# A change to a kernel

A Trainium2 kernel in raw Bass. Each change is traced through the code before it is run; then its result is given, and at the end why.

## The inputs

From the reference program:

~~~python
kernel_name = 'mk_xattn_ffn_d1_seqx_r4_1a51a3'
~~~

The reference program's inputs, by name, type and shape:

~~~text
x: float32 [4, 512, 512]
ctx_2048: float32 [4, 512, 512]
L0_xattn_Wh: float32 [4, 128, 128]
L0_xattn_wg_w: float32 [512, 512]
L0_xattn_wo_w: float32 [512, 512]
L0_xattn_gn_gamma: float32 [512]
L0_xattn_gn_beta: float32 [512]
L0_ffn_Wg: float32 [16, 512]
L0_ffn_W1: float32 [16, 352, 512]
L0_ffn_W3: float32 [16, 352, 512]
L0_ffn_W2: float32 [16, 512, 352]
L0_ffn_Ws1: float32 [704, 512]
L0_ffn_Ws3: float32 [704, 512]
L0_ffn_Ws2: float32 [512, 704]
~~~

## The kernel

This version passes the check below. Parts that the changes do not touch are left out, as marked.

~~~python
from contextlib import ExitStack
import concourse.bass as bass
from concourse import mybir
ALU = mybir.AluOpType
ACT = mybir.ActivationFunctionType
F32 = mybir.dt.float32
F32R = mybir.dt.float32r
BF16 = mybir.dt.bfloat16
I32 = mybir.dt.int32
U32 = mybir.dt.uint32
AX = mybir.AxisListType.X
P = 128
B, S, D = 4, 512, 512
H, HD = 4, 128
KT = D // P
ST = S // P
Q = 32
NQ = P // Q
TOK = B * S
NT = TOK // P
E, G, TOPG, TOPK = 16, 4, 2, 4
EG = E // G
INTER = 352
IC = 3
N_SHARED = 2
XR = 4
XG = 4
GR = 4
NW = E + N_SHARED
W13 = KT * 2 * INTER
WCOL = W13 + IC * D
NR = TOK * TOPK // P + E
NRP = NR + 4
PIECE = 2 * WCOL // NT
LN_EPS, GN_EPS = 1e-5, 1e-3
SENTINEL = -9.0
LAG, PACE = 3, 5
C_ID, C_UP, C_ONE = 0, 128, 256
C_IOTA, C_CAP, C_LT, C_LG, C_TILE, C_KDEC = 384, 400, 416, 672, 688, 768
C_EPS = 784
C_ALL = 786
HC_W, HC_WT = TOK, TOK + HD
HCOL = TOK + 2 * HD
AT_OFF = [0, 512, 896, 1152]
AT_COL = 1280
def pipeline(eng, tiles, parts, ramp=2, ring=2, each_pass=None):
    most = max(a for a, _ in parts)
    least = min(a for a, _ in parts)
    lo = min(max(0, ramp - least), tiles)
    hi = max(lo, tiles - max(0, most))
    hi -= (hi - lo) % ring
    def peeled(s):
        for ahead, fn in parts:
            t = s + ahead
            if 0 <= t < tiles:
                fn(t, t % ring, t // ring)
    for s in range(-max(0, most), lo):
        peeled(s)
    with eng.Fori(0, (hi - lo) // ring) as j:
        if each_pass:
            each_pass(j)
        for u in range(ring):
            for ahead, fn in parts:
                t = lo + u + ahead
                fn(ring * j + t, t % ring, j + t // ring)
    for s in range(hi, tiles - min(0, least)):
        peeled(s)
def stream(eng, phases, aheads, ring, ramp=2):
    most, least = max(aheads), min(aheads)
    starts = [sum(ph[0] for ph in phases[:i]) for i in range(len(phases) + 1)]
    def peeled(s):
        for i, ahead in enumerate(aheads):
            for p, (tiles, looped, fns, each_pass) in enumerate(phases):
                t = s + ahead - starts[p]
                if 0 <= t < tiles and fns[i]:
                    fns[i](t, t % ring, t // ring)
    at = -max(0, most)
    for p, (tiles, looped, fns, each_pass) in enumerate(phases):
        lo = starts[p] + min(max(0, ramp - least), tiles)
        hi = max(lo, starts[p] + tiles - max(0, most))
        hi = hi - (hi - lo) % ring if looped else lo
        while at < lo:
            peeled(at)
            at += 1
        if hi > lo:
            with eng.Fori(0, (hi - lo) // ring) as j:
                if each_pass:
                    each_pass(j)
                for u in range(ring):
                    for i, ahead in enumerate(aheads):
                        t = lo - starts[p] + u + ahead
                        if fns[i]:
                            fns[i](ring * j + t, t % ring, j + t // ring)
            at = hi
    while at < starts[-1] - min(0, least):
        peeled(at)
        at += 1
def xattn_moe(nc, x, heads, wg, wo, gn, wr, wexp, tables, qdecay, out):
    outer = ExitStack()
    with outer:
        def psum(name, shape, dt):
            return outer.enter_context(nc.psum_tensor(name, shape, dt))
        def sem(name):
            return outer.enter_context(nc.semaphore(name))
        def keep(name, shape, dt):
            return outer.enter_context(nc.sbuf_tensor(name, shape, dt))
# ... lines 107 to 115 left out
        with ExitStack() as front:
            wg_hi = front.enter_context(nc.sbuf_tensor("wg_hi", [P, KT, D], F32R))
            wg_lo = front.enter_context(nc.sbuf_tensor("wg_lo", [P, KT, D], F32R))
        with ExitStack() as early:
            def sb1(name, shape, dt):
                return early.enter_context(nc.sbuf_tensor(name, shape, dt))
# ... lines 122 to 135 left out
        with ExitStack() as front:
            xn_hi = front.enter_context(nc.sbuf_tensor("xn_hi", [P, 2, KT, P], F32R))
            xn_lo = front.enter_context(nc.sbuf_tensor("xn_lo", [P, 2, KT, P], F32R))
        with ExitStack() as mid:
            def sb2(name, shape, dt):
                return mid.enter_context(nc.sbuf_tensor(name, shape, dt))
# ... lines 142 to 157 left out
        def sb3(name, shape, dt):
            return keep(name, shape, dt)
        xg = sb3("xg", [P, XG, D], F32)
        xhi = sb3("xhi", [P, 2, KT * P], F32R)
        xlo = sb3("xlo", [P, 2, KT * P], F32R)
# ... lines 163 to 184 left out
        pick = sb3("pick", [P, NT, TOPK * E], F32)
        slotf = sb3("slotf", [P, NT * TOPK], F32)
        sloti = sb3("sloti", [P, NT * TOPK], I32)
        ecmp = sb3("ecmp", [1, NR, E], F32)
        tabf = sb3("tabf", [1, NRP + E], F32)
        order = sb3("order", [1, NRP + E], I32)
        packf = sb3("packf", [1, NR // XG], F32)
        packed = sb3("packed", [1, NR // XG], I32)
        ps = psum("ps", [P, 8, 512], F32)
        gate_d = nc.dram_tensor("gate_d", [TOK, D], F32, kind="Internal").ap()
        xn_d = nc.dram_tensor("xn_d", [TOK, D], F32, kind="Internal").ap()
        xslot_d = nc.dram_tensor("xslot_d", [NR * P, D], F32, kind="Internal").ap()
        yslot_d = nc.dram_tensor("yslot_d", [NR * P, D], F32, kind="Internal").ap()
        qdec_loaded = sem("qdec_loaded")
        c_loaded, w1_loaded, w3_loaded = sem("c_loaded"), sem("w1_loaded"), sem("w3_loaded")
        x_loaded = [sem(f"x_loaded{r}") for r in range(XR)]
        cbf_ready, zero_ready, zeroed = sem("cbf_ready"), sem("zero_ready"), sem("zeroed")
        s1_stats, s1_aggr, s1_std, s1_rstd, s1_xn = (sem(f"s1_{n}") for n in ("stats", "aggr", "std", "rstd", "xn"))
        s1_tr = sem("s1_tr")
        s1_xT, s1_xlo, s1_xnT = sem("s1_xT"), sem("s1_xlo"), sem("s1_xnT")
# ... lines 205 to 210 left out
        s_mm, s_abs, at_max, at_ready, o_mm, o_ready = (sem(n) for n in ("s_mm", "s_abs", "at_max", "at_ready", "o_mm", "o_ready"))
        sum_c, sum_w, sum_mm, sum_ready = (sem(n) for n in ("sum_c", "sum_w", "sum_mm", "sum_ready"))
        o_stats, o_aggr, o_std, o_rstd = (sem(n) for n in ("o_stats", "o_aggr", "o_std", "o_rstd"))
        gate_loaded = [sem(f"gate_loaded{p}") for p in range(2)]
        x3_loaded = [sem(f"x3_loaded{p}") for p in range(2)]
        o_normed, o_gamma, o_beta, gated = (sem(n) for n in ("o_normed", "o_gamma", "o_beta", "gated"))
        a_tr, a_xT, a_mm = (sem(n) for n in ("a_tr", "a_xT", "a_mm"))
        x1_ready, l_stats, l_aggr, l_std, l_rstd, xn_ready = (sem(n) for n in ("x1_ready", "l_stats", "l_aggr", "l_std", "l_rstd", "xn_ready"))
        b_tr, b_xT, r_mm, r_ready = (sem(n) for n in ("b_tr", "b_xT", "r_mm", "r_ready"))
        xn_stored = [sem(f"xn_stored{p}") for p in range(2)]
        rt, rt_exp, rt_sel, rt_mm, rt_slots, rt_done = (sem(n) for n in ("rt", "rt_exp", "rt_sel", "rt_mm", "rt_slots", "rt_done"))
        raw_loaded = [sem(f"raw_loaded{p}") for p in range(2)]
        first_hi, first_lo, w_hi = (sem(n) for n in ("first_hi", "first_lo", "w_hi"))
        w13_ready, w2_ready = sem("w13_ready"), sem("w2_ready")
        xg_loaded = [sem(f"xg_loaded{r}") for r in range(XG)]
        x_tr = sem("x_tr")
        x_hi, x_lo = sem("x_hi"), sem("x_lo")
        mm1 = sem("mm1")
        silu, h_ready, h_tr, h_hi, h_lo, h_pad = (sem(n) for n in ("silu", "h_ready", "h_tr", "h_hi", "h_lo", "h_pad"))
        mm2 = sem("mm2")
        y_out = sem("y_out")
        y_stored = [sem(f"y_stored{p}") for p in range(2)]
        scat_loaded = [sem(f"scat_loaded{r}") for r in range(XR)]
        scattered = [sem(f"scattered{r}") for r in range(XR)]
# ... lines 235 to 238 left out
        def hold(eng, sem, value):
            if type(value) is not int:
                value = eng.snap(eng.to_reg(value))
            eng.wait_ge(c_loaded, 16)
            eng.wait_ge(sem, value)
        def rows(dram, t):
            return dram[bass.ds(t * P, P), :]
        @block.sync
        def _(sp):
            sp.dma_start(xq[:, 0, :], rows(x, 0)).then_inc(x_loaded[0], 16)
            sp.dma_start(const[:, :], tables).then_inc(c_loaded, 16)
            sp.dma_start(xq[:, 1, :], rows(x, 1)).then_inc(x_loaded[1], 16)
            sp.dma_start(wg_sb[:, :, :], wg.rearrange("(k p) n -> p k n", p=P)).then_inc(w1_loaded, 16)
            def load_x(t, r, turn):
                if type(t) is int and t < 2:
                    return
                sp.wait_ge(s1_tr, t + 1)
                sp.dma_start(xq[:, r, :], rows(x, t)).then_inc(x_loaded[r], 16)
            def store_gate(t, r, turn):
                p = r % 2
                sp.wait_ge(s1_gate, 2 + t + 1)
                sp.dma_start(rows(gate_d, t), gate_out[:, p, :]).then_inc(gate_stored[p], 16)
            pipeline(sp, NT, [(3, load_x), (-1, store_gate)], ring=XR)
            sp.dma_start(wo_sb[:, :, :], wo.rearrange("(k p) n -> p k n", p=P)).then_inc(w3_loaded, 16)
# ... lines 263 to 268 left out
            for p in range(2):
                sp.wait_ge(gate_stored[p], 16 * (NT // 2))
            def load_gate(t, p, half):
                if type(t) is not int or t >= 2:
                    sp.wait_ge(a_tr, t - 1)
                sp.dma_start(gin[:, p, :], rows(gate_d, t)).then_inc(gate_loaded[p], 16)
            def load_x3(t, p, half):
                if type(t) is not int or t >= 2:
                    sp.wait_ge(x1_ready, t - 1)
                sp.dma_start(xin[:, p, :], rows(x, t)).then_inc(x3_loaded[p], 16)
            def store_xn(t, p, half):
                sp.wait_ge(xn_ready, t + 1)
                sp.dma_start(rows(xn_d, t), xr[:, p, :]).then_inc(xn_stored[p], 16)
            def load_tile(base, src):
                def fn(t, r, turn):
                    sp.wait_ge(x_tr, base + t + 1)
                    blocks = rows(src, t).rearrange("(c i) (q n) -> i q c n", i=Q, q=NQ)
                    for q in range(NQ):
                        sp.dma_start(xg[q * Q:(q + 1) * Q, r, :].rearrange("i (c n) -> i c n", c=NQ),
                                     blocks[:, q, :, :]).then_inc(xg_loaded[r], 16)
                return fn
            def first_tiles(t, p, half):
                if type(t) is int and t == NT - 2:
                    sp.wait_ge(gated, XG)
                    for r in range(XG):
                        sp.wait_ge(xn_stored[r % 2], 16 * (r // 2 + 1))
                        load_tile(0, xn_d)(r, r, 0)
            pipeline(sp, NT, [(2, load_gate), (-1, store_xn), (1, load_x3), (0, first_tiles)])
            for p in range(2):
                sp.wait_ge(xn_stored[p], 16 * (NT // 2))
            sp.wait_ge(r_ready, NT)
            def next_tile(t, r, turn):
                if type(t) is not int or t >= XG:
                    load_tile(0, xn_d)(t, r, turn)
            def store_y(t, r, turn):
                p = r % 2
                sp.wait_ge(y_out, 2 + NT + t + 1)
                sp.dma_start(rows(yslot_d, t), ysb[:, p, :]).then_inc(y_stored[p], 16)
            def store_out(t, r, turn):
                sp.wait_ge(y_out, 2 + NT + NR + t + 1)
                sp.wait_ge(comb, TOPK * (t + 1))
                sp.dma_start(rows(out, t), x1[:, t, :]).then_inc(out_stored[r % 2], 16)
            def load_scat(t, r, turn):
                if type(t) is not int or t >= XR:
                    sp.wait_ge(scattered[r], 16 * TOPK * turn)
                sp.dma_start(scat[:, r, :], rows(xn_d, t)).then_inc(scat_loaded[r], 16)
            pipeline(sp, NT, [(XG, next_tile), (-2, load_scat)], ring=XG)
            for r in range(XR):
                sp.wait_ge(scattered[r], 16 * TOPK * (NT // XR))
            stream(sp, [(NR, True, (load_tile(NT, xslot_d), store_y, None), None),
                        (NT, False, (load_tile(NT + NR, xn_d), None, store_out), None)], (XG, -1, -3), XG)
            for p in range(2):
                sp.wait_ge(out_stored[p], 16 * (NT // 2))
        @block.gpsimd
        def _(pool):
            def load_head(h):
                if h >= 2:
                    pool.wait_ge(s_mm, ST * (h - 1))
                pool.dma_start(head_in[:, h % 2, :], heads[h, :, :]).then_inc(head_loaded[h % 2], 16)
            pool.memset(zero[:, :], 0.0).then_inc(zero_ready, 1)
# ... lines 329 to 335 left out
            for p in range(2):
                pool.dma_start(raw[:, p, :], wexp[p, :, :]).then_inc(raw_loaded[p], 16)
            def diagonals(h, p, half):
                for j in range(ST):
# ... lines 340 to 347 left out
            def split(o, p, half, before):
# ... lines 349 to 352 left out
                hold(pool, w_hi, 2 * o - 3)
                pool.tensor_tensor(wlo[:, p, up], raw[:, p, up], whi[:, p, up].bitcast(F32), ALU.subtract).then_inc(w13_ready, 1)
                hold(pool, mm2, before)
                pool.tensor_copy(whi[:, p, down], raw[:, p, down]).then_inc(w_hi, 1)
                hold(pool, w_hi, 2 * o - 2)
                pool.tensor_tensor(wlo[:, p, down], raw[:, p, down], whi[:, p, down].bitcast(F32), ALU.subtract).then_inc(w2_ready, 1)
            def next_raw(o, p):
                hold(pool, w13_ready, o + 1)
                hold(pool, w2_ready, o + 1)
                pool.dma_start(raw[:, p, :], wexp[bass.ds(o + 2, 1), :, :].rearrange("a p n -> p (a n)")).then_inc(raw_loaded[p], 16)
            def affine(t, p, half):
                hold(pool, o_normed, t + 1)
                pool.tensor_tensor(o_sb[:, bass.ds(t, 1), :], o_sb[:, bass.ds(t, 1), :], gn_sb[:, 0:1, :], ALU.mult).then_inc(o_gamma, 1)
                hold(pool, o_gamma, t + 1)
                pool.tensor_tensor(o_sb[:, bass.ds(t, 1), :], o_sb[:, bass.ds(t, 1), :], gn_sb[:, 1:2, :], ALU.add).then_inc(o_beta, 1)
            pool.wait_ge(w3_loaded, 48)
            pipeline(pool, NT, [(0, affine)], ramp=0)
            for o in range(2):
                pool.wait_ge(first_lo, NT)
                pool.dma_start(raw[:, o, :], wexp[o + 2, :, :]).then_inc(raw_loaded[o], 16)
            pool.wait_ge(rt_slots, 1)
            pool.wait_ge(zeroed, 16 * (NR // 8))
            for t in range(NT):
                pool.wait_ge(scat_loaded[t % XR], 16 * (t // XR + 1))
# ... lines 377 to 381 left out
            def tiles_through(o):
                return pool.value_load(order[0:1, bass.ds(o + NRP - 2, 1)], min_val=NT, max_val=NT + NR)
            def set_and_next(o, p, half):
                split(o + 2, p, half + 1, tiles_through(o + 2))
                next_raw(o + 2, p)
# ... lines 387 to 389 left out
            for p in range(2):
                pool.wait_ge(y_stored[p], 16 * (NR // 2))
            pool.wait_ge(w2_ready, NW)
            for t in range(NT):
                if t >= GR:
                    pool.wait_ge(comb, TOPK * (t - GR + 1))
                for k in range(TOPK):
                    pool.indirect_dma_start(
                        out=gath[:, t % GR, k, :], out_offset=None, in_=yslot_d,
                        in_offset=bass.IndirectOffsetOnAxis(ap=sloti[:, t * TOPK + k:t * TOPK + k + 1], axis=0)).then_inc(gathered[t % GR], 16)
        @block.scalar
        def _(act):
# ... lines 402 to 406 left out
            def wg_split():
                act.wait_ge(w1_loaded, 16)
                for k in range(KT):
                    act.activation(wg_hi[:, k, :], wg_sb[:, k, :], ACT.Copy).then_inc(wg_high, 1)
            def std_1(t, p, half):
                act.wait_ge(s1_aggr, t + 1)
                act.activation(sd1[:, p, 0:1], mv1[:, p, 1:2], ACT.Sqrt, bias=const[:, C_EPS:C_EPS + 1]).then_inc(s1_std, 1)
            def evac_1(t, p, half):
                act.wait_ge(s1_tr, XR + t + 1)
                act.wait_ge(s1_mm, t + 1)
                act.activation(xn_hi[:, p, :, :], ps[:, p, :], ACT.Copy).then_inc(s1_xT, 1)
            def keep_1(t, p, half):
                act.wait_ge(s1_xlo, t + 1)
                act.activation(xnT[:, :, bass.ds(t * P, P)], ps[:, p, :].rearrange("p (k n) -> p k n", k=KT), ACT.Copy).then_inc(s1_xnT, 1)
            def relu_1(t, p, half):
                act.wait_ge(s1_mm, 2 + t + 1)
                if type(t) is not int or t >= 2:
                    act.wait_ge(gate_stored[p], 16 * half)
                act.activation(gate_out[:, p, :], ps[:, 2 + p, :], ACT.Relu).then_inc(s1_gate, 1)
            def wg_first(t, p, half):
                if type(t) is int and t == 1:
                    wg_split()
            pipeline(act, NT, [(2, std_1), (2, wg_first), (0, evac_1), (-1, relu_1), (0, keep_1)])
            def head(h, p, half):
                act.wait_ge(o_mm, ST * h)
                for tt in range(ST):
                    act.wait_ge(v_mm, ST * h + tt + 1)
                    act.activation(v_sb[:, tt, :], ps[:, (1 + tt) % 2, :], ACT.Copy).then_inc(v_ready, 1)
                act.wait_ge(sum_mm, h + 1)
                act.wait_ge(o_ready, ST * h)
                act.activation(v_sum, ps[:, 1, :], ACT.Copy).then_inc(sum_ready, 1)
                for j in range(ST):
                    act.wait_ge(s_mm, ST * h + j + 1)
                    n = S - P * j
                    act.activation(at_sb[:, AT_OFF[j]:AT_OFF[j] + n], ps[:, 4 + j % 2, 0:n], ACT.Abs,
                                   scale=const[:, bass.ds(C_KDEC + h * ST + j, 1)]).then_inc(s_abs, 1)
# ... lines 443 to 450 left out
            def first_high(t, p, half):
                act.activation(whi_all[:, bass.ds(t * PIECE, PIECE)], raw_all[:, bass.ds(t * PIECE, PIECE)], ACT.Copy).then_inc(first_hi, 1)
            def evac_a(t, p, half):
                act.wait_ge(a_tr, t + 1)
                if type(t) is not int or t >= 2:
                    act.wait_ge(a_mm, t - 1)
                act.activation(xT[:, p, :, :], ps[:, p, :], ACT.Copy).then_inc(a_xT, 1)
            def evac_b(t, p, half):
                act.wait_ge(b_tr, t + 1)
                if type(t) is not int or t >= 2:
                    act.wait_ge(r_mm, t - 1)
                act.activation(xT2[:, p, :, :], ps[:, 4 + p, :], ACT.Copy).then_inc(b_xT, 1)
            def std_3(t, p, half):
                act.wait_ge(l_aggr, t + 1)
                act.activation(sd1[:, p, 0:1], mv1[:, p, 1:2], ACT.Sqrt, bias=const[:, C_EPS:C_EPS + 1]).then_inc(l_std, 1)
            pipeline(act, NT, [(1, evac_a), (-1, evac_b), (0, std_3), (0, first_high)])
            act.wait_ge(rt, 2)
            act.activation(score[:, :, :], score[:, :, :], ACT.Exp).then_inc(rt_exp, 1)
            def silu_g(base):
                def fn(t, p, half):
                    act.wait_ge(mm1, 2 + base + t + 1)
                    act.wait_ge(h_ready, base + t)
                    act.activation(sg[:, :], ps[:, 2, 0:INTER], ACT.Silu).then_inc(silu, 1)
                return fn
            def x_high(base):
                def fn(t, p, half):
                    act.wait_ge(x_tr, XG + base + t + 1)
                    act.wait_ge(mm1, base + t + 1)
                    act.activation(xhi[:, p, :], ps[:, p, :], ACT.Copy).then_inc(x_hi, 1)
                return fn
            def h_high(base):
                def fn(t, p, half):
                    act.wait_ge(h_tr, base + t + 1)
                    act.wait_ge(mm2, base + t)
                    act.activation(hhi[:, :], ps[:, 4, 0:IC * P], ACT.Copy).then_inc(h_hi, 1)
                return fn
            def y_evac(t, p, half):
                act.wait_ge(mm2, NT + t + 1)
                if type(t) is not int or t >= 2:
                    act.wait_ge(y_stored[p], 16 * half)
                act.activation(ysb[:, p, :], ps[:, 5 + p, :], ACT.Copy).then_inc(y_out, 1)
            pipeline(act, NT, [(1, x_high(0)), (0, silu_g(0)), (0, h_high(0))])
            stream(act, [(NR, True, (x_high(NT), silu_g(NT), y_evac, h_high(NT)), None),
                         (NT, True, (x_high(NT + NR), silu_g(NT + NR), None, h_high(NT + NR)), None)], (1, 0, -1, 0), 2)
        @block.tensor
        def _(pe):
            pe.sem_inc(s1_tr, XR)
            pe.sem_inc(s1_mm, 2)
            pe.sem_inc(mm1, 2)
            pe.wait_ge(c_loaded, 16)
            def transposes(dst, src, n, done):
                for k in range(n):
                    mm = pe.transpose(dst[:, k * P:(k + 1) * P], src[:, k * P:(k + 1) * P], ident)
                mm.then_inc(done, 1)
            def tr_1(t, r, turn):
                p = r % 2
                pe.wait_ge(s1_xn, t + 1)
                if type(t) is not int or t >= 2:
                    pe.wait_ge(s1_xlo, t - 1)
                    pe.wait_ge(s1_xnT, t - 1)
                transposes(ps[:, p, :], xq[:, r, :], KT, s1_tr)
            def gate_1(t, r, turn):
                p = r % 2
                pe.wait_ge(s1_xlo, t + 1)
# ... lines 515 to 525 left out
            def head(h, p, half):
                ctxT = head_in[:, p, 0:TOK]
                w = head_in[:, p, HC_W:HC_W + HD]
                wT = head_in[:, p, HC_WT:HC_WT + HD]
                pe.wait_ge(head_loaded[p], 16 * (half + 1))
                pe.wait_ge(v_ready, ST * h)
                pe.matmul(ps[:, 0, 0:HD], wT, wT, start=True, stop=True).then_inc(g_mm, 1)
                for tt in range(ST):
                    if tt == 1:
                        pe.wait_ge(g_ready, h + 1)
                    if tt >= 2:
                        pe.wait_ge(v_ready, ST * h + tt - 1)
                    for b in range(B):
                        mm = pe.matmul(ps[:, (1 + tt) % 2, b * HD:(b + 1) * HD], ctxT[:, b * S + tt * P:b * S + (tt + 1) * P], w,
                                       start=True, stop=True)
                    mm.then_inc(v_mm, 1)
                pe.wait_ge(v_ready, ST * h + ST - 1)
                pe.wait_ge(sum_w, B * (h + 1))
                pe.matmul(ps[:, 1, :], ones, w_sum, start=True, stop=True).then_inc(sum_mm, 1)
                for b in range(B):
                    pe.wait_ge(q_ready, B * h + max(b - 1, 0))
                    pe.matmul(ps[:, 2 + b % 2, :], g_sb[:, :], xnT[:, bass.ds(h, 1), b * S:(b + 1) * S],
                              start=True, stop=True).then_inc(q_mm, 1)
                pe.wait_ge(q_ready, B * h + B)
                for j in range(ST):
                    pe.wait_ge(s_abs, ST * h + max(j - 1, 0))
                    for b in range(B):
                        mm = pe.matmul(ps[:, 4 + j % 2, 0:S - P * j], ctxT[:, b * S + j * P:b * S + (j + 1) * P],
                                       q_sb[:, b, P * j:S], start=(b == 0), stop=(b == B - 1))
                    mm.then_inc(s_mm, 1)
                pe.wait_ge(v_ready, ST * h + ST)
                for i in range(ST):
                    pe.wait_ge(at_ready, ST * h + i + 1)
                    pe.wait_ge(o_ready, ST * h + max(i - 1, 0))
                    for j in range(i + 1):
                        a = at_sb[:, AT_OFF[j] + (i - j) * P:AT_OFF[j] + (i - j + 1) * P]
                        mm = pe.matmul(ps[:, 6 + i % 2, :], a, v_sb[:, j, :], start=(j == 0), stop=(j == i))
                    mm.then_inc(o_mm, 1)
# ... lines 564 to 567 left out
            def tr_a(t, p, half):
                pe.wait_ge(gated, t + 1)
                if type(t) is not int or t >= 2:
                    pe.wait_ge(a_xT, t - 1)
                transposes(ps[:, p, :], gin[:, p, :], KT, a_tr)
# ... lines 573 to 579 left out
            def tr_b(t, p, half):
                pe.wait_ge(xn_ready, t + 1)
                if type(t) is not int or t >= 2:
                    pe.wait_ge(b_xT, t - 1)
                transposes(ps[:, 4 + p, :], xr[:, p, :], KT, b_tr)
            def router(t, p, half):
                pe.wait_ge(b_xT, t + 1)
                if type(t) is not int or t >= 2:
                    pe.wait_ge(r_ready, t - 1)
# ... lines 589 to 591 left out
            pipeline(pe, NT, [(1, tr_a), (0, proj), (-1, tr_b), (-2, router)])
            def route(t, r, turn):
                if type(t) is not int or t != 1:
                    return
# ... lines 596 to 603 left out
            def up(base, which):
                def fn(t, r, turn):
                    p = r % 2
                    a, need = which(t, 2 + r)
                    pe.wait_ge(x_lo, base + t + 1)
                    pe.wait_ge(h_ready, base + t)
                    pe.wait_ge(w13_ready, need)
                    for m in range(2):
                        for k in range(KT):
                            c = (2 * k + m) * INTER
                            xh, xl = xhi[:, p, k * P:(k + 1) * P], xlo[:, p, k * P:(k + 1) * P]
                            wh, wl = whi[:, a, c:c + INTER], wlo[:, a, c:c + INTER]
                            pe.matmul(ps[:, 2 + m, 0:INTER], xh, wh, start=(k == 0), stop=False)
                            pe.matmul(ps[:, 2 + m, 0:INTER], xh, wl, start=False, stop=False)
                            mm = pe.matmul(ps[:, 2 + m, 0:INTER], xl, wh, start=False, stop=(k == KT - 1))
                    mm.then_inc(mm1, 1)
                return fn
            def down(base, which):
                def fn(t, r, turn):
                    p = r % 2
                    a, need = which(t, (r + 2) % XG)
                    pe.wait_ge(h_lo, base + t + 1)
                    pe.wait_ge(w2_ready, need)
                    pe.wait_ge(y_out, base + t + 1)
                    for k in range(IC):
                        c = W13 + k * D
                        hh, hl = hhi[:, k * P:(k + 1) * P], hlo[:, k * P:(k + 1) * P]
                        wh, wl = whi[:, a, c:c + D], wlo[:, a, c:c + D]
                        pe.matmul(ps[:, 5 + p, :], hh, wh, start=(k == 0), stop=False)
                        pe.matmul(ps[:, 5 + p, :], hh, wl, start=False, stop=False)
                        mm = pe.matmul(ps[:, 5 + p, :], hl, wh, start=False, stop=(k == IC - 1))
                    mm.then_inc(mm2, 1)
                return fn
            def tr_h(base):
                def fn(t, p, half):
                    pe.wait_ge(h_ready, base + t + 1)
                    pe.wait_ge(h_lo, base + t)
                    transposes(ps[:, 4, :], hx[:, :], IC, h_tr)
                return fn
            words = []
            def load_words(j):
                words[:] = [pe.value_load(packed[0:1, bass.ds(j + i, 1)], min_val=0, max_val=32 ** XG - 1) for i in range(2)]
# ... lines 646 to 658 left out
        def _(dve):
            def norm_1(t, r, turn):
                p = r % 2
                hold(dve, x_loaded[r], 16 * (turn + 1))
# ... lines 663 to 667 left out
                dve.wait_ge(s1_rstd, t + 1)
                dve.tensor_scalar(xq[:, r, :], xq[:, r, :], mv1[:, p, 0:1], sd1[:, p, 1:2], ALU.subtract, ALU.mult).then_inc(s1_xn, 1)
            def low_1(t, r, turn):
                p = r % 2
                dve.wait_ge(s1_xT, t + 1)
                if type(t) is not int or t >= 2:
                    dve.wait_ge(s1_mm, t + 1)
                dve.tensor_tensor(xn_lo[:, p, :, :], ps[:, p, :].rearrange("p (k n) -> p k n", k=KT),
                                  xn_hi[:, p, :, :].bitcast(F32), ALU.subtract).then_inc(s1_xlo, 1)
            def wg_rest(t, r, turn):
                if type(t) is int and t == 1:
                    for k in range(KT):
                        dve.wait_ge(wg_high, k + 1)
                        dve.tensor_tensor(wg_lo[:, k, :], wg_sb[:, k, :], wg_hi[:, k, :].bitcast(F32), ALU.subtract).then_inc(wg_low, 1)
            pipeline(dve, NT, [(2, norm_1), (2, wg_rest), (0, low_1)], ring=XR)
            dve.sem_inc(x_tr, XG)
            dve.wait_ge(qdec_loaded, 16)
            def head(h, p, half):
                dve.wait_ge(g_mm, h + 1)
                dve.wait_ge(q_mm, B * h)
                dve.tensor_copy(g_sb[:, :], ps[:, 0, 0:HD]).then_inc(g_ready, 1)
                dve.wait_ge(sum_mm, h)
                dve.wait_ge(sum_w, B * h)
                dve.tensor_reduce(ctx_sum[:, :], head_in[:, p, 0:TOK].rearrange("p (b s) -> p b s", b=B), AX, ALU.add).then_inc(sum_c, 1)
                dve.wait_ge(sum_c, h + 1)
                for b in range(B):
                    dve.tensor_scalar(w_sum[:, b * HD:(b + 1) * HD], head_in[:, p, HC_W:HC_W + HD], ctx_sum[:, b:b + 1], None,
                                      ALU.mult).then_inc(sum_w, 1)
                dve.wait_ge(s_mm, ST * h)
                for b in range(B):
                    dve.wait_ge(q_mm, B * h + b + 1)
                    dve.tensor_tensor(q_sb[:, b:b + 1, :], ps[:, 2 + b % 2:3 + b % 2, :], qdec[:, bass.ds(h, 1), :], ALU.mult).then_inc(q_ready, 1)
                for j in range(ST):
                    dve.wait_ge(s_abs, ST * h + j + 1)
                    blk = at_sb[:, AT_OFF[j]:AT_OFF[j] + S - P * j]
                    dve.tensor_scalar(blk, blk, 1.0, 0.0, ALU.subtract, ALU.max).then_inc(at_max, 1)
                dve.wait_ge(sum_ready, h + 1)
                for i in range(ST):
                    dve.wait_ge(o_mm, ST * h + i + 1)
                    dve.tensor_tensor(o_sb[:, :, :].rearrange("p (b i) n -> p b i n", i=ST)[:, :, i, bass.ds(h * HD, HD)],
                                      ps[:, 6 + i % 2, :].rearrange("p (b n) -> p b n", b=B), v_sum.rearrange("p (b n) -> p b n", b=B),
                                      ALU.add).then_inc(o_ready, 1)
                    dve.wait_ge(o_ready, ST * h + i + 1)
                    for b in range(B):
                        t = b * ST + i
                        st = dve.bn_stats(st3[:, t, bass.ds(h, 1), :], o_sb[:, t, bass.ds(h * HD, HD)])
                st.then_inc(o_stats, 1)
# ... lines 715 to 723 left out
            def first_low(t, p, half):
                dve.wait_ge(first_hi, t + 1)
                at = bass.ds(t * PIECE, PIECE)
                dve.tensor_tensor(wlo_all[:, at], raw_all[:, at], whi_all[:, at].bitcast(F32), ALU.subtract).then_inc(first_lo, 1)
            def norm_o(t, p, half):
                dve.tensor_scalar(o_sb[:, bass.ds(t, 1), :], o_sb[:, bass.ds(t, 1), :], mv3[:, bass.ds(t, 1), 0],
                                  sd3[:, 1, bass.ds(t, 1)], ALU.subtract, ALU.mult).then_inc(o_normed, 1)
            def gate_o(t, p, half):
                dve.wait_ge(o_beta, t + 1)
                dve.wait_ge(gate_loaded[p], 16 * (half + 1))
                dve.tensor_tensor(gin[:, p:p + 1, :], gin[:, p:p + 1, :], o_sb[:, bass.ds(t, 1), :], ALU.mult).then_inc(gated, 1)
            def norm_x1(t, p, half):
# ... lines 736 to 745 left out
                if type(t) is not int or t >= 2:
                    dve.wait_ge(b_tr, t - 1)
                    dve.wait_ge(xn_stored[p], 16 * half)
                dve.tensor_scalar(xr[:, p:p + 1, :], x1[:, bass.ds(t, 1), :], mv1[:, p, 0:1], sd1[:, p, 1:2],
                                  ALU.subtract, ALU.mult).then_inc(xn_ready, 1)
            def keep_logits(t, p, half):
                dve.wait_ge(r_mm, t + 1)
                dve.tensor_copy(logits[:, bass.ds(t, 1), :], ps[:, 6 + p:7 + p, 0:E]).then_inc(r_ready, 1)
            pipeline(dve, NT, [(3, norm_o), (2, gate_o), (0, norm_x1), (-1, first_low), (-2, keep_logits)])
            dve.wait_ge(first_lo, NT)
            dve.sem_inc(w13_ready, 2)
            dve.sem_inc(w2_ready, 2)
            steps = [0]
            def step(ins):
                steps[0] += 1
                ins.then_inc(rt, 1)
                dve.wait_ge(rt, steps[0])
            dve.wait_ge(r_ready, NT)
            for p in range(2):
                dve.wait_ge(xn_stored[p], 16 * (NT // 2))
            dve.memset(hx[:, :], 0.0).then_inc(h_pad, 1)
            step(dve.tensor_reduce(rmax[:, 0, :], logits[:, :, :], AX, ALU.max))
            step(dve.tensor_tensor(score[:, :, :], logits[:, :, :], rmax[:, 0, :, None].to_broadcast([P, NT, E]), ALU.subtract))
            def h_mult(base):
                def fn(t, p, half):
                    dve.wait_ge(silu, base + t + 1)
                    dve.wait_ge(h_tr, base + t)
                    dve.tensor_tensor(hx[:, 0:INTER], ps[:, 3, 0:INTER], sg[:, :], ALU.mult).then_inc(h_ready, 1)
                return fn
            def x_turn(base):
                def fn(t, r, turn):
                    p = r % 2
                    dve.wait_ge(xg_loaded[r], 16 * NQ * (base // XG + turn + 1))
                    if base or type(t) is not int or t >= 2:
                        dve.wait_ge(x_lo, base + t - 1)
                    dve.transpose(ps[:, p, :], xg[:, r, :].rearrange("p (c k j) -> p k c j", c=NQ, k=KT)).then_inc(x_tr, 1)
                return fn
            def x_low(base):
                def fn(t, r, turn):
                    p = r % 2
                    dve.wait_ge(x_hi, base + t + 1)
                    dve.tensor_tensor(xlo[:, p, :], ps[:, p, :], xhi[:, p, :].bitcast(F32), ALU.subtract).then_inc(x_lo, 1)
                return fn
            def h_low(base):
                def fn(t, p, half):
                    dve.wait_ge(h_hi, base + t + 1)
                    dve.tensor_tensor(hlo[:, :], ps[:, 4, 0:IC * P], hhi[:, :].bitcast(F32), ALU.subtract).then_inc(h_lo, 1)
                return fn
            def add_shared(base):
              def fn(t, r, turn):
                p = r % 2
                dve.wait_ge(mm2, base + t + 1)
                dve.tensor_tensor(x1[:, bass.ds(t, 1), :], x1[:, bass.ds(t, 1), :], ps[:, 5 + p:6 + p, :], ALU.add).then_inc(y_out, 1)
              return fn
# ... lines 800 to 844 left out
            def r_slots():
                step(dve.tensor_tensor(pick[:, :, :].rearrange("p t (k e) -> p t k e", k=TOPK), hot,
                                       slot[:, :].rearrange("p (t e) -> p t e", t=NT)[:, :, None, :].to_broadcast([P, NT, TOPK, E]), ALU.mult))
                step(dve.tensor_reduce(slotf[:, :], pick[:, :, :].rearrange("p t (k e) -> p (t k) e", k=TOPK), AX, ALU.add))
                dve.tensor_copy(sloti[:, :], slotf[:, :]).then_inc(rt_slots, 1)
            def r_tables():
# ... lines 851 to 863 left out
                dve.tensor_copy(packed[:, :], packf[:, :]).then_inc(rt_done, 1)
            def route(t, r, turn):
                if type(t) is int and t < 4:
                    for part in ((r_scores, r_groups), (r_experts,), (r_places, r_slots), (r_tables,))[t]:
                        part()
            issued = {"comb": 0, "y_out": 2 + NT + NR}
            def add_last(t, r, turn):
                p = r % 2
                dve.wait_ge(mm2, NT + NR + t + 1)
                if issued["comb"]:
                    dve.wait_ge(comb, issued["comb"])
                dve.tensor_tensor(x1[:, t:t + 1, :], x1[:, t:t + 1, :], ps[:, 5 + p:6 + p, :], ALU.add).then_inc(y_out, 1)
                issued["y_out"] += 1
            def combine(quarter):
                def fn(s, r, turn):
                    begin, end = (max(0, min(TOPK * NT, ((4 * u + v) - 4 * LAG) * PACE // 4)) for u, v in ((s, quarter), (s, quarter + 1)))
                    for n in range(begin, end):
                        t, k = n // TOPK, n % TOPK
                        if k == 0:
                            dve.wait_ge(gathered[t % GR], 16 * TOPK * (t // GR + 1))
                        dve.wait_ge(y_out, issued["y_out"])
                        if n:
                            dve.wait_ge(comb, n)
                        dve.scalar_tensor_tensor(x1[:, t:t + 1, :], gath[:, t % GR, k:k + 1, :], top8[:, t:t + 1, k],
                                                 x1[:, t:t + 1, :], ALU.mult, ALU.add).then_inc(comb, 1)
                        issued["comb"] += 1
                return fn
            pipeline(dve, NT, [(2, x_turn(0)), (1, x_low(0)), (0, h_mult(0)), (-1, add_shared(0)), (0, h_low(0)), (1, route)], ring=XG)
            stream(dve, [(NR, True, (x_turn(NT), None, x_low(NT), None, h_mult(NT), None, None, h_low(NT), None), None),
                         (NT, False, (x_turn(NT + NR), combine(0), x_low(NT + NR), combine(1), h_mult(NT + NR), add_last, combine(2),
                                      h_low(NT + NR), combine(3)), None)], (2, 0, 1, 0, 0, -1, 0, 0, 0), XG)
def constants():
    import numpy as np
    c = np.zeros((P, C_ALL), np.float32)
    r = np.arange(P)
    c[:, C_ID:C_ID + P] = np.eye(P)
    c[:, C_UP:C_UP + P] = r[:, None] < r[None, :]
    c[:, C_ONE:C_ONE + P] = 1.0
    e = np.arange(E)
    c[:, C_IOTA:C_IOTA + E] = e
    c[:, C_CAP:C_CAP + E] = P * e
    c[:, C_LT:C_LT + E * E] = (e[None, :] < e[:, None]).reshape(-1)
    g = np.arange(G)
    c[:, C_LG:C_LG + G * G] = (g[None, :] < g[:, None]).reshape(-1)
    c[:, C_TILE:C_TILE + NR] = np.arange(NR)
    c[:, C_EPS] = LN_EPS
    c[:, C_EPS + 1] = GN_EPS
    gam = 1.0 - 2.0 ** (-5.0 - np.arange(H, dtype=np.float64))
    query = gam[:, None] ** -np.arange(S, dtype=np.float64)[None, :]
    key = 1.0 / query / np.sqrt(np.cumsum(query, axis=1)) / np.sqrt(float(HD))
    c[:, C_KDEC:C_KDEC + H * ST] = key.reshape(H * ST, P).T
    return c, query.astype(np.float32)
def kernel(**inputs):
    import numpy as np
    import concourse.bacc as bacc
    from concourse.bass_utils import run_bass_kernel_spmd as run
    x = np.ascontiguousarray(inputs["x"]).reshape(TOK, D)
    ctxT = np.ascontiguousarray(inputs["ctx_2048"]).reshape(TOK, D).T.reshape(H, HD, TOK)
    wh = np.ascontiguousarray(inputs["L0_xattn_Wh"])
    heads = np.concatenate([ctxT, wh, wh.transpose(0, 2, 1)], axis=2)
    gn = np.stack([inputs["L0_xattn_gn_gamma"], inputs["L0_xattn_gn_beta"]])
    def pieces(w1, w3, w2):
        def blocked(w):
            return w.T.reshape(NQ, KT, Q, INTER).transpose(1, 0, 2, 3).reshape(KT, P, INTER)
        up = np.stack([blocked(w1), blocked(w3)], axis=2)
        down = np.zeros((IC * P, D), w2.dtype)
        down[:INTER] = w2.T
        return np.concatenate([up.transpose(1, 0, 2, 3).reshape(P, W13),
                               down.reshape(IC, P, D).transpose(1, 0, 2).reshape(P, IC * D)], axis=1)
    w1, w3, w2 = (np.asarray(inputs[f"L0_ffn_W{n}"]) for n in (1, 3, 2))
    s1, s3, s2 = (np.asarray(inputs[f"L0_ffn_Ws{n}"]) for n in (1, 3, 2))
    shared = [pieces(s1[i * INTER:(i + 1) * INTER], s3[i * INTER:(i + 1) * INTER], s2[:, i * INTER:(i + 1) * INTER])
              for i in range(N_SHARED)]
    wexp = np.stack([shared[0]] + [pieces(w1[e], w3[e], w2[e]) for e in range(E)] + [shared[1]])
    tables, qdecay = constants()
    arrays = {"x_in": x, "heads_in": heads, "wg_in": inputs["L0_xattn_wg_w"], "wo_in": inputs["L0_xattn_wo_w"],
              "gn_in": gn, "router_in": np.asarray(inputs["L0_ffn_Wg"]).T, "wexp_in": wexp,
              "tables_in": tables, "qdecay_in": qdecay}
    arrays = {n: np.ascontiguousarray(a) for n, a in arrays.items()}
    nc = bacc.Bacc("TRN2", target_bir_lowering=False, num_devices=1)
    aps = [nc.dram_tensor(n, a.shape, mybir.dt.from_np(a.dtype), kind="ExternalInput").ap() for n, a in arrays.items()]
    out = nc.dram_tensor("y_out", (B, S, D), F32, kind="ExternalOutput").ap()
    xattn_moe(nc, *aps, out.rearrange("b s d -> (b s) d"))
    r = run(nc, [arrays], core_ids=[0])
    return r.results[0]["y_out"]
~~~

## The check

Each version is built for the chip and then run in the instruction-level simulator with its race detector on. The run must end, and the outputs must be finite and agree with the reference within bounds. A version can fail by a data race, a semaphore race, a deadlock, NaN or inf, wrong values, a read of memory that it has not written, or a refusal by the build. The simulator fills memory that was never written with NaN and refuses most reads of bytes that still belong to an earlier tile.

## Change 1, to the kernel above

~~~diff
--- before.py
+++ after.py
@@ -192,6 +192,7 @@
         packed = sb3("packed", [1, NR // XG], I32)
         ps = psum("ps", [P, 8, 512], F32)
         gate_d = nc.dram_tensor("gate_d", [TOK, D], F32, kind="Internal").ap()
+        xt_d = nc.dram_tensor("xt_d", [TOK, D], F32, kind="Internal").ap()
         xn_d = nc.dram_tensor("xn_d", [TOK, D], F32, kind="Internal").ap()
         xslot_d = nc.dram_tensor("xslot_d", [NR * P, D], F32, kind="Internal").ap()
         yslot_d = nc.dram_tensor("yslot_d", [NR * P, D], F32, kind="Internal").ap()
@@ -217,6 +218,7 @@
         a_tr, a_xT, a_mm = (sem(n) for n in ("a_tr", "a_xT", "a_mm"))
         x1_ready, l_stats, l_aggr, l_std, l_rstd, xn_ready = (sem(n) for n in ("x1_ready", "l_stats", "l_aggr", "l_std", "l_rstd", "xn_ready"))
         b_tr, b_xT, r_mm, r_ready = (sem(n) for n in ("b_tr", "b_xT", "r_mm", "r_ready"))
+        xt_stored = [sem(f"xt_stored{p}") for p in range(2)]
         xn_stored = [sem(f"xn_stored{p}") for p in range(2)]
         rt, rt_exp, rt_sel, rt_mm, rt_slots, rt_done = (sem(n) for n in ("rt", "rt_exp", "rt_sel", "rt_mm", "rt_slots", "rt_done"))
         raw_loaded = [sem(f"raw_loaded{p}") for p in range(2)]
@@ -279,27 +281,35 @@
             def store_xn(t, p, half):
                 sp.wait_ge(xn_ready, t + 1)
                 sp.dma_start(rows(xn_d, t), xr[:, p, :]).then_inc(xn_stored[p], 16)
-            def load_tile(base, src):
+            def load_block(t, r, turn):
+                sp.wait_ge(x_lo, NT + t - XG + 1)
+                blocks = rows(xslot_d, t).rearrange("(c i) (q n) -> i q c n", i=Q, q=NQ)
+                for q in range(NQ):
+                    sp.dma_start(xg[q * Q:(q + 1) * Q, r, :].rearrange("i (c n) -> i c n", c=NQ),
+                                 blocks[:, q, :, :]).then_inc(xg_loaded[r], 16)
+            def load_shared(base):
                 def fn(t, r, turn):
-                    sp.wait_ge(x_tr, base + t + 1)
-                    blocks = rows(src, t).rearrange("(c i) (q n) -> i q c n", i=Q, q=NQ)
-                    for q in range(NQ):
-                        sp.dma_start(xg[q * Q:(q + 1) * Q, r, :].rearrange("i (c n) -> i c n", c=NQ),
-                                     blocks[:, q, :, :]).then_inc(xg_loaded[r], 16)
-                return fn
+                    if base or type(t) is not int or t >= XG:
+                        sp.wait_ge(x_lo, base + t - XG + 1)
+                    sp.dma_start(xg[:, r, :], rows(xt_d, t)).then_inc(xg_loaded[r], 16)
+                return fn
+            def store_xt(t, p, *_):
+                sp.wait_ge(b_xT, t + 1)
+                sp.dma_start(rows(xt_d, t), xT2[:, p % 2, :, :].rearrange("p k n -> p (k n)")).then_inc(xt_stored[p % 2], 16)
             def first_tiles(t, p, half):
                 if type(t) is int and t == NT - 2:
                     sp.wait_ge(gated, XG)
                     for r in range(XG):
-                        sp.wait_ge(xn_stored[r % 2], 16 * (r // 2 + 1))
-                        load_tile(0, xn_d)(r, r, 0)
-            pipeline(sp, NT, [(2, load_gate), (-1, store_xn), (1, load_x3), (0, first_tiles)])
+                        sp.wait_ge(xt_stored[r % 2], 16 * (r // 2 + 1))
+                        load_shared(0)(r, r, 0)
+            pipeline(sp, NT, [(2, load_gate), (-1, store_xn), (1, load_x3), (-2, store_xt), (0, first_tiles)])
             for p in range(2):
                 sp.wait_ge(xn_stored[p], 16 * (NT // 2))
+                sp.wait_ge(xt_stored[p], 16 * (NT // 2))
             sp.wait_ge(r_ready, NT)
             def next_tile(t, r, turn):
                 if type(t) is not int or t >= XG:
-                    load_tile(0, xn_d)(t, r, turn)
+                    load_shared(0)(t, r, turn)
             def store_y(t, r, turn):
                 p = r % 2
                 sp.wait_ge(y_out, 2 + NT + t + 1)
@@ -315,8 +325,8 @@
             pipeline(sp, NT, [(XG, next_tile), (-2, load_scat)], ring=XG)
             for r in range(XR):
                 sp.wait_ge(scattered[r], 16 * TOPK * (NT // XR))
-            stream(sp, [(NR, True, (load_tile(NT, xslot_d), store_y, None), None),
-                        (NT, False, (load_tile(NT + NR, xn_d), None, store_out), None)], (XG, -1, -3), XG)
+            stream(sp, [(NR, True, (load_block, store_y, None), None),
+                        (NT, False, (load_shared(NT + NR), None, store_out), None)], (XG, -1, -3), XG)
             for p in range(2):
                 sp.wait_ge(out_stored[p], 16 * (NT // 2))
         @block.gpsimd
@@ -459,6 +469,7 @@
                 act.wait_ge(b_tr, t + 1)
                 if type(t) is not int or t >= 2:
                     act.wait_ge(r_mm, t - 1)
+                    act.wait_ge(xt_stored[p], 16 * half)
                 act.activation(xT2[:, p, :, :], ps[:, 4 + p, :], ACT.Copy).then_inc(b_xT, 1)
             def std_3(t, p, half):
                 act.wait_ge(l_aggr, t + 1)
@@ -472,11 +483,16 @@
                     act.wait_ge(h_ready, base + t)
                     act.activation(sg[:, :], ps[:, 2, 0:INTER], ACT.Silu).then_inc(silu, 1)
                 return fn
-            def x_high(base):
-                def fn(t, p, half):
-                    act.wait_ge(x_tr, XG + base + t + 1)
+            def x_high_routed(t, r, turn):
+                p = r % 2
+                act.wait_ge(x_tr, t + 1)
+                act.wait_ge(mm1, NT + t + 1)
+                act.activation(xhi[:, p, :], ps[:, p, :], ACT.Copy).then_inc(x_hi, 1)
+            def x_high_shared(base):
+                def fn(t, r, turn):
+                    act.wait_ge(xg_loaded[r], (16 * NT + 16 * NQ * NR) // XG * (base > 0) + 16 * (turn + 1))
                     act.wait_ge(mm1, base + t + 1)
-                    act.activation(xhi[:, p, :], ps[:, p, :], ACT.Copy).then_inc(x_hi, 1)
+                    act.activation(xhi[:, r % 2, :], xg[:, r, :], ACT.Copy).then_inc(x_hi, 1)
                 return fn
             def h_high(base):
                 def fn(t, p, half):
@@ -484,14 +500,15 @@
                     act.wait_ge(mm2, base + t)
                     act.activation(hhi[:, :], ps[:, 4, 0:IC * P], ACT.Copy).then_inc(h_hi, 1)
                 return fn
-            def y_evac(t, p, half):
+            def y_evac(t, r, turn):
+                p = r % 2
                 act.wait_ge(mm2, NT + t + 1)
                 if type(t) is not int or t >= 2:
-                    act.wait_ge(y_stored[p], 16 * half)
+                    act.wait_ge(y_stored[p], 16 * (XG // 2 * turn + r // 2))
                 act.activation(ysb[:, p, :], ps[:, 5 + p, :], ACT.Copy).then_inc(y_out, 1)
-            pipeline(act, NT, [(1, x_high(0)), (0, silu_g(0)), (0, h_high(0))])
-            stream(act, [(NR, True, (x_high(NT), silu_g(NT), y_evac, h_high(NT)), None),
-                         (NT, True, (x_high(NT + NR), silu_g(NT + NR), None, h_high(NT + NR)), None)], (1, 0, -1, 0), 2)
+            pipeline(act, NT, [(1, x_high_shared(0)), (0, silu_g(0)), (0, h_high(0))], ring=XG)
+            stream(act, [(NR, True, (x_high_routed, silu_g(NT), y_evac, h_high(NT)), None),
+                         (NT, True, (x_high_shared(NT + NR), silu_g(NT + NR), None, h_high(NT + NR)), None)], (1, 0, -1, 0), XG)
         @block.tensor
         def _(pe):
             pe.sem_inc(s1_tr, XR)
@@ -680,7 +697,6 @@
                         dve.wait_ge(wg_high, k + 1)
                         dve.tensor_tensor(wg_lo[:, k, :], wg_sb[:, k, :], wg_hi[:, k, :].bitcast(F32), ALU.subtract).then_inc(wg_low, 1)
             pipeline(dve, NT, [(2, norm_1), (2, wg_rest), (0, low_1)], ring=XR)
-            dve.sem_inc(x_tr, XG)
             dve.wait_ge(qdec_loaded, 16)
             def head(h, p, half):
                 dve.wait_ge(g_mm, h + 1)
@@ -772,19 +788,17 @@
                     dve.wait_ge(h_tr, base + t)
                     dve.tensor_tensor(hx[:, 0:INTER], ps[:, 3, 0:INTER], sg[:, :], ALU.mult).then_inc(h_ready, 1)
                 return fn
-            def x_turn(base):
-                def fn(t, r, turn):
-                    p = r % 2
-                    dve.wait_ge(xg_loaded[r], 16 * NQ * (base // XG + turn + 1))
-                    if base or type(t) is not int or t >= 2:
-                        dve.wait_ge(x_lo, base + t - 1)
-                    dve.transpose(ps[:, p, :], xg[:, r, :].rearrange("p (c k j) -> p k c j", c=NQ, k=KT)).then_inc(x_tr, 1)
-                return fn
+            def x_turn(t, r, turn):
+                p = r % 2
+                dve.wait_ge(xg_loaded[r], 16 * NT // XG + 16 * NQ * (turn + 1))
+                dve.wait_ge(x_lo, NT + t - 1)
+                dve.transpose(ps[:, p, :], xg[:, r, :].rearrange("p (c k j) -> p k c j", c=NQ, k=KT)).then_inc(x_tr, 1)
             def x_low(base):
                 def fn(t, r, turn):
                     p = r % 2
                     dve.wait_ge(x_hi, base + t + 1)
-                    dve.tensor_tensor(xlo[:, p, :], ps[:, p, :], xhi[:, p, :].bitcast(F32), ALU.subtract).then_inc(x_lo, 1)
+                    whole = ps[:, p, :] if base == NT else xg[:, r, :]
+                    dve.tensor_tensor(xlo[:, p, :], whole, xhi[:, p, :].bitcast(F32), ALU.subtract).then_inc(x_lo, 1)
                 return fn
             def h_low(base):
                 def fn(t, p, half):
@@ -888,9 +902,9 @@
                                                  x1[:, t:t + 1, :], ALU.mult, ALU.add).then_inc(comb, 1)
                         issued["comb"] += 1
                 return fn
-            pipeline(dve, NT, [(2, x_turn(0)), (1, x_low(0)), (0, h_mult(0)), (-1, add_shared(0)), (0, h_low(0)), (1, route)], ring=XG)
-            stream(dve, [(NR, True, (x_turn(NT), None, x_low(NT), None, h_mult(NT), None, None, h_low(NT), None), None),
-                         (NT, False, (x_turn(NT + NR), combine(0), x_low(NT + NR), combine(1), h_mult(NT + NR), add_last, combine(2),
+            pipeline(dve, NT, [(1, x_low(0)), (0, h_mult(0)), (-1, add_shared(0)), (0, h_low(0)), (1, route)], ring=XG)
+            stream(dve, [(NR, True, (x_turn, None, x_low(NT), None, h_mult(NT), None, None, h_low(NT), None), None),
+                         (NT, False, (None, combine(0), x_low(NT + NR), combine(1), h_mult(NT + NR), add_last, combine(2),
                                       h_low(NT + NR), combine(3)), None)], (2, 0, 1, 0, 0, -1, 0, 0, 0), XG)
 def constants():
     import numpy as np
@@ -922,9 +936,11 @@
     wh = np.ascontiguousarray(inputs["L0_xattn_Wh"])
     heads = np.concatenate([ctxT, wh, wh.transpose(0, 2, 1)], axis=2)
     gn = np.stack([inputs["L0_xattn_gn_gamma"], inputs["L0_xattn_gn_beta"]])
-    def pieces(w1, w3, w2):
-        def blocked(w):
-            return w.T.reshape(NQ, KT, Q, INTER).transpose(1, 0, 2, 3).reshape(KT, P, INTER)
+    def plain(w):
+        return w.T.reshape(KT, P, INTER)
+    def blocked(w):
+        return w.T.reshape(NQ, KT, Q, INTER).transpose(1, 0, 2, 3).reshape(KT, P, INTER)
+    def pieces(w1, w3, w2, blocked):
         up = np.stack([blocked(w1), blocked(w3)], axis=2)
         down = np.zeros((IC * P, D), w2.dtype)
         down[:INTER] = w2.T
@@ -932,9 +948,9 @@
                                down.reshape(IC, P, D).transpose(1, 0, 2).reshape(P, IC * D)], axis=1)
     w1, w3, w2 = (np.asarray(inputs[f"L0_ffn_W{n}"]) for n in (1, 3, 2))
     s1, s3, s2 = (np.asarray(inputs[f"L0_ffn_Ws{n}"]) for n in (1, 3, 2))
-    shared = [pieces(s1[i * INTER:(i + 1) * INTER], s3[i * INTER:(i + 1) * INTER], s2[:, i * INTER:(i + 1) * INTER])
+    shared = [pieces(s1[i * INTER:(i + 1) * INTER], s3[i * INTER:(i + 1) * INTER], s2[:, i * INTER:(i + 1) * INTER], plain)
               for i in range(N_SHARED)]
-    wexp = np.stack([shared[0]] + [pieces(w1[e], w3[e], w2[e]) for e in range(E)] + [shared[1]])
+    wexp = np.stack([shared[0]] + [pieces(w1[e], w3[e], w2[e], blocked) for e in range(E)] + [shared[1]])
     tables, qdecay = constants()
     arrays = {"x_in": x, "heads_in": heads, "wg_in": inputs["L0_xattn_wg_w"], "wo_in": inputs["L0_xattn_wo_w"],
               "gn_in": gn, "router_in": np.asarray(inputs["L0_ffn_Wg"]).T, "wexp_in": wexp,
~~~

### Trace

1. Hunks in order.
   - `xt_d`, a DRAM tensor [2048, 512] F32, and the semaphores `xt_stored[0..1]` are added.
   - SP: `load_tile` is split into `load_block` (routed, four DMAs) and `load_shared` (one DMA from `xt_d`). Both wait on `x_lo`. `store_xt` copies `xT2` to `xt_d` at ahead -2. `first_tiles`, `next_tile` and the stream are rewired.
   - ACT: `evac_b` gains an `xt_stored` wait. `x_high` is split into a routed form (PSUM banks 0/1) and a shared form (`xg`). `y_evac` and the loops move from ring 2 to ring 4.
   - DVE: `sem_inc(x_tr, XG)` is removed. `x_turn` becomes routed only. `x_low` reads `xg` for shared tiles. The first pipeline loses its ahead-2 part.
   - Host: shared experts use `plain`, routed experts use `blocked`.

2. Constants: NT=16, NR=64+16=80, XG=4. Shared tiles count `x_lo` 1..16, routed 17..96, last shared 97..112.

3. SP pipeline with least -2: lo=min(4,16)=4, hi=14, difference 10, so hi stays 14. Does `first_tiles` still see an int 14? Step 14 is peeled, so yes. `store_xt` covers t=0,1 at s=2,3, t=2..11 in the loop and t=12..15 at s=14..17, slot t%2. All 16 tiles are stored.

4. `xT2` reuse: can `evac_b` overwrite a slot that is being stored? Tile 2 (p=0, half=1) waits `xt_stored[0]` >= 16, which is tile 0 stored. Tile 3 waits the same on slot 1, and tile 15 waits `xt_stored[1]` >= 112, which is tiles 1..13. The store itself waits `b_xT` >= t+1. Tiles t and t+2 of one semaphore are never in flight together, so 16 cannot be met by a mix of DMAs, which is the hazard the Trainium skill's page on DMA describes for a shared semaphore.

5. Does that new wait form a cycle? ACT reaches `evac_b(t)` at step t+1, behind `evac_a(t+2)`. That needs gate tile t+2, the first item of SP step t. The remaining SP items of step t need `xn_ready` t, `x1_ready` t and `b_xT` t-1, all produced from tiles at or before t-1. None needs `evac_b(t)`. With t=5: SP step 5 stores tile 3 after `b_xT` >= 4, and `evac_b(3)` is at ACT step 4. The chain goes backwards only.

6. `xt_d` reads: the early load of tile r waits `xt_stored[r % 2]` >= 16*(r//2+1), so tiles 0..3 wait for 16, 16, 32, 32. Each count names exactly that tile. Later loads follow the waits for 128 on both semaphores. Every row is written and landed before its read. The source and destination are both plain [128, 512] rows. The dtype of `xT2` is declared in left-out lines. If it were F32R, the same skill page says such a source is read as float32.

7. `xg` slot reuse. Shared tile 4 waits `x_lo` >= 1: tile 0 was read by `x_high_shared` (before `x_hi`) and by `x_low` (incrementing `x_lo`), both finished. Routed tile 0 waits 16+0-4+1=13, which is shared tile 12 in slot 0. Routed tile 79 waits 92, routed tile 75. Last shared tile 0 waits 96-3=93, routed tile 76; tile 15 waits 108, shared tile 11. All five checks name the slot's prior occupant.

8. `xg_loaded` thresholds. Per slot: 4 shared loads of 16 give 64, and 20 routed tiles of 64 give 1280. `x_turn` waits 64+64*(turn+1): 128 for routed tile 0, 1344 for tile 79. The last pass waits (256+5120)//4=1344 plus 16*(turn+1). `x_high_shared(0)` waits 16*(turn+1). Exact. Each next load in a slot follows consumption of the previous one, so partial counts do not mix.

9. Does DVE read `xg` in `x_low` without its own load wait? It waits `x_hi` >= base+t+1. The ACT instruction behind that increment came after the `xg_loaded` wait, so the order is transitive. `xhi` overwrite: `mm1` starts at 2, so waiting base+t+1 means tile t-2's matmul is finished, and that matmul waited for `x_lo` of t-2. The `xlo` overwrite is covered through `x_hi`.

10. `x_tr` after removal of the increment: the printed users are `x_turn` (increment) and `x_high_routed`, waiting t+1, which is 1 for the first routed tile. No printed SP wait on `x_tr` remains. The removed increment also ordered `xg` loads behind DVE's first stage; `gated` >= 4 stays in `first_tiles` and is later in DVE's stream.

11. PSUM banks 0/1: `x_turn(0)` waits `x_lo` >= 15 and `x_turn(1)` >= 16. Who touched those banks before? `tr_a` and `evac_a`, which ACT finished before any `x_hi`, and DVE has waited `x_hi`. For t=2 the wait is 17, routed tile 0 fully split. ACT reads bank t%2 after `x_tr`; the DVE write for t+1 is in the other bank. No collision there.

12. DVE pipeline bounds: most=1, least=-1, lo=3, hi=15, difference 12, divisible by 4. `route` needs int t in 0..3, and these fall at s=-1,0,1,2, all peeled. Routing parts stay complete. The bodies of several routing functions are left out, but their order is unchanged. `x_low(0)` and `add_shared` handle dynamic t through `r` and `bass.ds`.

13. ACT ring 4: pipeline lo=2, hi=14. Stream phase 0: lo=3, hi=79; phase 1: lo=83, hi=95; each difference is a multiple of 4. `y_evac` waits 16*(2*turn + r//2): t=7 gives turn 1, r 3, 48, equal to 16*(7//2). `silu_g` and `h_high` ignore their slot argument.

14. Progress in the first pass: SP step s waits `x_lo` >= s+1, and DVE issues `x_low(s)` at step s-1. `load_scat(4)` at SP step 6 waits for scatter 0, which needs the r_slots part at DVE step 1, i.e. shared tiles up to 2, already loaded. The pool's scatters wait on `scat_loaded`, fed by SP steps that need shared progress on weight set 0 and, from tile 4 on, earlier scatters. Routed loads wait on tile s at step s while DVE runs one ahead. No cycle.

15. Values. `xT2` column k*128+n, partition p holds feature k*128+p of token n. `plain` gives `w.T.reshape(KT, P, INTER)`, the same feature order. Tokens stay in natural order, matching `x1` in `add_shared` and `add_last`. Routed tiles keep the blocked order with blocked weights. Entries 0 and 17 of `wexp` are plain and serve exactly the two shared passes.

16. Could `xT2` share bytes with a later buffer that `xt_stored` does not guard? The declarations are in left-out lines, so this stays open and is not counted as a fault. Operands are legal: ACT and DVE read SBUF from partition 0, and no DMA touches PSUM. SBUF does not grow.

17. Weighing: no printed line gives a fault. The riskiest new access is the `store_xt` DMA reading `xT2` while ACT refills it. It is closed by `act.wait_ge(xt_stored[p], 16 * half)`. The residual risk is hidden aliasing of `xT2`, or a hidden use of `x_tr`. The forecast is a pass.

Verdict before the run: it passes the check (chance of passing: 82 in 100).

### Result

The version failed with a data race.

~~~text
RaceCondition: Single-core race (core 0)
WRITE(pick) without proper synchronization with prior op READ(xT2) that updates xt_stored0 to 128, but this WRITE only waited on xt_stored0 >= 112. The prior op is SDMA packets on HWDGE queue of SP (qSPDynamicHW) engines 0,1,2,3,4,5,6,7,8,9,10,11,12,13,14,15 (#113 on engine 0).
Prior Instruction I-314 :  SP DMACopy wait:S[b_xT]>=15 out=[dt.float32@xt_d_set+917504:[[512, 128], [1, 512]]] in=[dt.float32@xT2_set:[[1024, 128], [1, 512]]] queue=qSPDynamicHW mode=Copy oob_is_err=True cce_op=AluOpType.bypass single_packet=False ant_dge_precooked=True  update:S[xt_stored0]+=16
Current Instruction I-5747 : DVE TensorTensor wait:S[rt]>=24 out=[dt.float32@pick_set:[[1024, 128], [1, 1024]]] in=[dt.float32@onehot_set:[[1024, 128], [1, 1024]], dt.float32@slot_set:[[256, 128], [16, 16], [0, 4], [1, 16]]] op=AluOpType.mult  update:S[rt]++1
~~~

## Trying a fix

The message pairs the SP store of xt_d+917504, tile 14, still reading xT2, with the DVE multiply into pick in r_slots. They likely share bytes: pick is allocated by sb3 after the with block of mid ends; the declaration of xT2 is left out. Tile 14 raises xt_stored0 to 128. DVE knows only 112, through evac_b(14) on ACT and the logits. r_ready >= 16 proves that PE has read xT2, but not that the new store_xt DMA has. A repair must order every later reuse behind all 16 stores. The DVE loop that already waits for xn_stored is the place: r_slots follows it, ACT follows through rt >= 2, and the pool's scatters through rt_slots. SP already waits for both counts. Step 16 raised the aliasing but discounted it.

~~~diff
--- before.py
+++ after.py
@@ -780,4 +780,5 @@
             for p in range(2):
                 dve.wait_ge(xn_stored[p], 16 * (NT // 2))
+                dve.wait_ge(xt_stored[p], 16 * (NT // 2))
             dve.memset(hx[:, :], 0.0).then_inc(h_pad, 1)
             step(dve.tensor_reduce(rmax[:, 0, :], logits[:, :, :], AX, ALU.max))
~~~

Each semaphore receives eight stores of 16, so 128 is the exact final count and covers tiles 14 and 15. The stores need only b_xT, which ACT reaches before rt, so no cycle arises. No space is added. The remaining risk is a second reuse, in a left-out line, that neither DVE nor rt orders, or a fault in the reworked streams that the first race hid. A pass is likely. Chance of passing: 88 in 100.

The patched version passed the check.

The run confirms the wait; on a chip the patched version was not run. It cures the fault: the reuse now follows both last stores. The `hx` memset and the first routing steps lose their overlap with those stores. A wait just before the multiply in `r_slots` would guard `pick` and the writes ordered after it, but not the routing writes before it. "The stores need only b_xT" is false: SP issues them in order, also behind `xn_ready`, `x1_ready` and `gated`, all raised before DVE's new wait.

## Why change 1 failed

The rule that decides is in the Trainium skill's page on DMA: only the full completion count shows that a DMA is done. Before the change no DMA in the printed lines read `xT2`; its reader was likely the router matmul on PE, in left-out lines, which `r_ready` covers. On a chip nothing keeps a late read of the buffer from picking up its next owner's values. How often that happens was not measured.

The trace in hindsight. Step 16 asked the right question, whether `xT2` shares bytes "with a later buffer that `xt_stored` does not guard", then left it "open and is not counted as a fault". Step 4 had checked only the refill by `evac_b`, not the first write by a later owner.

The printed code gave strong signs. `mid` is an `ExitStack` that closes before the `sb3` buffers are allocated. DVE waits `dve.wait_ge(xn_stored[p], 16 * (NT // 2))` just before the routing writes, although no printed DVE write after it refills `xr`: that is likely the guard for a DMA reader of a retired buffer. The change added the matching wait on SP only.

Step 14 noted that the `r_slots` part runs at DVE step 1 with shared tiles up to 2. Those tiles are loaded by `first_tiles`, before SP's final wait, so that wait does not reach DVE in time. Step 17 named `act.wait_ge(xt_stored[p], 16 * half)` as closing the riskiest access; it closes the refills but not the last store of each slot.

To carry over. When a change makes a scoped SBUF buffer the source of a DMA, check that each later write to the same bytes, by an engine or by a DMA, is ordered after the last DMA read of each slot. For an engine, a wait for the full count of that DMA, its own or through a chain, gives that order. A wait for a slot's refill stops one store short.
